# Startup ordering of the stacked query buffers and the row-maxima DMA in a hand-synchronised attention and FFN block

A Trainium2 kernel in raw Bass, reviewed for correctness before it was run.

## The reference

~~~python
import numpy as np
import jax
import jax.numpy as jnp
def _softmax(x, axis=-1):
    return jax.nn.softmax(x, axis=axis)
def _gelu(x):
    return jax.nn.gelu(x, approximate=True)
def _silu(x):
    return jax.nn.silu(x)
def _sigmoid(x):
    return jax.nn.sigmoid(x)
def _layernorm(x, axis=-1, eps=1e-05):
    m = jnp.mean(x, axis=axis, keepdims=True)
    v = jnp.var(x, axis=axis, keepdims=True)
    return (x - m) / jnp.sqrt(v + eps)
def _scatter_add(tgt, idx, src, axis=0):
    return tgt.at[idx].add(src)
def _segment_sum(src, seg, n):
    return jax.ops.segment_sum(src, seg, n)
kernel_name = 'mk_seq_postln_d1_jaxref_r8_047b36'
def setup_inputs(seed: int=0):
    np.random.seed(seed)
    _w = jnp.asarray
    def _L0_attn_setup():
        import jax, jax.numpy as jnp
        import numpy as np
        B, T, C = (4, 256, 128)
        NH = 16
        HS = C // NH
        key = jax.random.key(seed)
        k1, k2, k3, k4, k5 = jax.random.split(key, 5)
        s_in = 1.0 / np.sqrt(C)
        x = jax.random.normal(k1, (B, T, C), dtype=jnp.float32)
        w_attn = jax.random.normal(k2, (C, 3 * C), dtype=jnp.float32) * s_in
        b_attn = jnp.zeros((3 * C,), dtype=jnp.float32)
        w_proj = jax.random.normal(k3, (C, C), dtype=jnp.float32) * s_in
        b_proj = jnp.zeros((C,), dtype=jnp.float32)
        return {'x': x, 'w_attn': w_attn, 'b_attn': b_attn, 'w_proj': w_proj, 'b_proj': b_proj}
    _L0_attn_in = _L0_attn_setup()
    def _L0_ffn_setup():
        import jax, jax.numpy as jnp
        import numpy as np
        DIM = 128
        def _reference_tuple_inner(x, W_r, W_k, W_v, mu_r, mu_k):
            B, T, C = x.shape
            x_prev = jnp.concatenate([jnp.zeros((B, 1, C), x.dtype), x[:, :-1, :]], axis=1)
            xr = mu_r * x + (1.0 - mu_r) * x_prev
            xk = mu_k * x + (1.0 - mu_k) * x_prev
            r = jax.nn.sigmoid(jnp.einsum('btc,dc->btd', xr, W_r))
            k = jnp.einsum('btc,dc->btd', xk, W_k)
            k_act = jnp.square(jax.nn.relu(k))
            out = r * jnp.einsum('btc,dc->btd', k_act, W_v)
            new_state = x[:, -1, :]
            return (out, new_state)
        key = jax.random.key(seed)
        ks = jax.random.split(key, 6)
        B, T, C = (8, 256, DIM)
        x = jax.random.normal(ks[0], (B, T, C), dtype=jnp.float32)
        s = 1.0 / np.sqrt(C)
        W_r = jax.random.uniform(ks[1], (C, C), jnp.float32, -s, s)
        W_k = jax.random.uniform(ks[2], (C, C), jnp.float32, -s, s)
        W_v = jax.random.uniform(ks[3], (C, C), jnp.float32, -s, s)
        mu_r = jax.random.uniform(ks[4], (C,), jnp.float32)
        mu_k = jax.random.uniform(ks[5], (C,), jnp.float32)
        return {'x': x, 'W_r': W_r, 'W_k': W_k, 'W_v': W_v, 'mu_r': mu_r, 'mu_k': mu_k}
    _L0_ffn_in = _L0_ffn_setup()
    _d = {'L0_attn_x': _L0_attn_in['x'], 'L0_attn_w_attn': _L0_attn_in['w_attn'], 'L0_attn_b_attn': _L0_attn_in['b_attn'], 'L0_attn_w_proj': _L0_attn_in['w_proj'], 'L0_attn_b_proj': _L0_attn_in['b_proj'], 'L0_ffn_W_r': _L0_ffn_in['W_r'], 'L0_ffn_W_k': _L0_ffn_in['W_k'], 'L0_ffn_W_v': _L0_ffn_in['W_v'], 'L0_ffn_mu_r': _L0_ffn_in['mu_r'], 'L0_ffn_mu_k': _L0_ffn_in['mu_k']}
    _x0 = _d['L0_attn_x']
    _d['L0_attn_x'] = jax.random.normal(jax.random.fold_in(jax.random.key(seed), 1), (8, 512, 128), dtype=_x0.dtype)
    del _x0
    return _d
def reference(L0_attn_x, L0_attn_w_attn, L0_attn_b_attn, L0_attn_w_proj, L0_attn_b_proj, L0_ffn_W_r, L0_ffn_W_k, L0_ffn_W_v, L0_ffn_mu_r, L0_ffn_mu_k):
    def _L0_attn_ref(x, w_attn, b_attn, w_proj, b_proj):
        import jax, jax.numpy as jnp
        import numpy as np
        B, T, C = (4, 256, 128)
        NH = 16
        HS = C // NH
        Bsz, Tlen, Cdim = x.shape
        qkv = x @ w_attn + b_attn
        q, k, v = jnp.split(qkv, 3, axis=2)
        def heads(t):
            return t.reshape(Bsz, Tlen, NH, HS).transpose(0, 2, 1, 3)
        q, k, v = (heads(q), heads(k), heads(v))
        scale = 1.0 / np.sqrt(HS).astype(np.float32)
        att = jnp.einsum('bhqd,bhkd->bhqk', q, k) * scale
        causal = jnp.tril(jnp.ones((Tlen, Tlen), dtype=bool))
        att = jnp.where(causal, att, -jnp.inf)
        att = jax.nn.softmax(att, axis=-1)
        y = jnp.einsum('bhqk,bhkd->bhqd', att, v)
        y = y.transpose(0, 2, 1, 3).reshape(Bsz, Tlen, Cdim)
        return y @ w_proj + b_proj
    def _L0_ffn_ref(x, W_r, W_k, W_v, mu_r, mu_k):
        import jax, jax.numpy as jnp
        import numpy as np
        DIM = 128
        def _reference_tuple_inner(x, W_r, W_k, W_v, mu_r, mu_k):
            B, T, C = x.shape
            x_prev = jnp.concatenate([jnp.zeros((B, 1, C), x.dtype), x[:, :-1, :]], axis=1)
            xr = mu_r * x + (1.0 - mu_r) * x_prev
            xk = mu_k * x + (1.0 - mu_k) * x_prev
            r = jax.nn.sigmoid(jnp.einsum('btc,dc->btd', xr, W_r))
            k = jnp.einsum('btc,dc->btd', xk, W_k)
            k_act = jnp.square(jax.nn.relu(k))
            out = r * jnp.einsum('btc,dc->btd', k_act, W_v)
            new_state = x[:, -1, :]
            return (out, new_state)
        return _reference_tuple_inner(x, W_r, W_k, W_v, mu_r, mu_k)[0]
    x = L0_attn_x
    x = _layernorm(x + _L0_attn_ref(x, L0_attn_w_attn, L0_attn_b_attn, L0_attn_w_proj, L0_attn_b_proj), axis=-1)
    x = _layernorm(x + _L0_ffn_ref(x, L0_ffn_W_r, L0_ffn_W_k, L0_ffn_W_v, L0_ffn_mu_r, L0_ffn_mu_k), axis=-1)
    return x
_drawn_inputs = setup_inputs
def setup_inputs(seed=0):
    import zlib
    import numpy as np
    out = dict(_drawn_inputs(seed))
    spreads = {'L0_attn_b_attn': (0.0, 0.1), 'L0_attn_b_proj': (0.0, 0.1)}
    factors = {'L0_ffn_W_r': 3.02, 'L0_ffn_mu_r': 6.064}
    for name, (base, spread) in spreads.items():
        noise = np.random.default_rng([zlib.crc32(name.encode()), seed]).standard_normal(out[name].shape)
        drawn = base * np.exp(spread * noise) if base else spread * noise
        out[name] = jnp.asarray(drawn.astype(out[name].dtype))
    for name, factor in factors.items():
        out[name] = (out[name] * factor).astype(out[name].dtype)
    return out
~~~

## The kernel before

This version failed with a data race:

~~~text
RaceCondition: Single-core race (core 0)
WRITE(q_st1) without proper synchronization with prior op WRITE(q_st1) which is DVE instruction #12, but this WRITE is only synchronized with DVE instructions through #11. The current op is SDMA packets on HWDGE queue of SP (qSPDynamicHW) engines 0,1 (#29 on engine 0).
Prior Instruction I-4504 : DVE Memset out=[dt.uint32@q_st1_set:[[4096, 128], [1, 4096]]] mode=Const constant=0  update:S[consts_v]++1
Current Instruction I-90 :  SP DMACopy out=[dt.bfloat16@q_st1_set+393216:[[8192, 2], [512, 16], [1, 512]]] in=[dt.bfloat16@zero_b_set:[[512, 32], [1, 1], [1, 512]]] queue=qSPDynamicHW mode=Copy oob_is_err=True cce_op=AluOpType.bypass single_packet=False ant_dge_precooked=False  update:S[q_stacked]+=16
~~~

Parts that the change does not touch are left out, as marked.

~~~python
from contextlib import ExitStack
import concourse.bass as bass
from concourse import mybir
F32 = mybir.dt.float32
BF16 = mybir.dt.bfloat16
U32 = mybir.dt.uint32
ALU = mybir.AluOpType
ACT = mybir.ActivationFunctionType
P = 128
NB, T, C = 8, 512, 128
NH = 16
HD = C // NH
NT = T // P
HG = 4
SLOTS = NH // HG
SCALE = float(HD) ** -0.5
EPS = 1e-5
LOWEST = -3.4e38
MASKED = -1e30
Q_PARTS = (0, 0, 0, 1, 1, 2)
K_PARTS = (0, 1, 2, 0, 1, 0)
MAX_ROW = len(Q_PARTS) * HD
PAIRS = SLOTS // 2
VW = 32
PCOL = (0, 512, 1024, 896)
PW = 1280
EX_PAIR = ([(0, 1), (0, 3)], [(1, 0)], [(0, 0)], [(0, 2), (1, 2)], [(1, 1), (1, 3)])
MX_PAIR = ([(0, 2)], [(0, 3)], [(1, 3)], [(0, 0), (1, 0)], [(1, 2)], [(0, 1), (1, 1)])
EX_FILLS = [[(2 * p + h, t) for h, t in fill] for p in range(HG // 2) for fill in EX_PAIR]
MX_FILLS = [[(2 * p + h, t) for h, t in fill] for p in range(HG // 2) for fill in MX_PAIR]
EX_UNITS, MX_UNITS = len(EX_FILLS), len(MX_FILLS)
STEPS = MX_UNITS
NO_EX = (7, 8)
EX_AT = {step: u for u, step in enumerate(s for s in range(STEPS) if s not in NO_EX)}
PV_AT = {1: 0, 3: 1, 7: 2, 9: 3}
PE_AT = {"maxT0": 2, "xT": 4, "q": 7, "k": 10, "Y1": 12, "maxT1": 16, "ynT": 17, "proj": 20, "v": 23, "maxT2": 26,
         "x1T": 30, "Y0": 35, "kT": 38, "maxT3": 41, "r": 42, "kv": 44}
ACT_AT = {"maxT0": 2, "xT": 4, "q": 6, "sums1": 9, "k": 11, "q_mid": 12, "k_mid": 15, "maxT1": 16, "ynT": 16, "norm2":
          20, "norm2b": 23, "v": 25, "maxT2": 26, "share0": 31, "share1": 32, "sums0": 33, "share2": 36, "share3": 37,
          "kT": 38, "maxT3": 40, "r": 41}
DVE_AT = {"aggregates2": 0, "q": 10, "Y1": 11, "k": 12, "add1": 20, "stats1": 22, "stats1b": 22, "aggregates1": 23,
          "norm1b": 26, "norm1": 27, "Y0": 35, "gated": 44, "add2": 46, "stats2": 47, "stats2b": 47}
POOL_AT = {"deviations2": 0, "residual": 1, "q_low": 2, "k_low": 3, "deviations1": 6, "mix1": 7, "mix0": 9, "squares":
           9}
MX_BANKS = 3
EX_BANKS = 2
def head_of(g, h):
    return h * SLOTS + g
SHARED_ORDER = sorted(PE_AT, key=PE_AT.get)
HEAD_ORDER = "xT q k v wT bp maxT3".split()
TAIL_ORDER = ["Y1"]
SHARED_BANK = dict.fromkeys("maxT0 xT q Y1 maxT1 proj v maxT2 Y0 kT maxT3 kv wT".split(), 0) | \
# ... lines 53 to 69 left out
SHARED_USES = shared_uses()
LOOP_FROM, LOOP_TO = 2, 6
# ... lines 72 to 84 left out
def block_kernel(nc, x, w_attn, b_attn, w_proj, b_proj, W_r, W_k, W_v, mu_r, mu_k, out):
    with ExitStack() as ctx:
        def sb(name, shape, dt=F32):
            return ctx.enter_context(nc.sbuf_tensor(name, shape, dt))
        def sem(name):
            return ctx.enter_context(nc.semaphore(name))
# ... lines 91 to 96 left out
        w_q = sb("w_q", [P, C])
        w_k = sb("w_k", [P, C])
        w_o = sb("w_o", [P, C])
        w_ffn = sb("w_ffn", [P, 3, C])
        w_ffnT = sb("w_ffnT", [P, 3, C])
        b_q = sb("b_q", [P, 1])
        b_k = sb("b_k", [P, 1])
        b_v = sb("b_v", [P, 1])
        b_v_wide = sb("b_v_wide", [P, P])
        b_o = sb("b_o", [P, C])
        b_out = sb("b_out", [P, C])
        mu = [sb(f"mu{i}", [P, 1]) for i in range(2)]
        mu_rest = [sb(f"mu_rest{i}", [P, 1]) for i in range(2)]
        exponent = sb("exponent", [P, NT])
        x_in = [sb(f"x_in{i}", [P, NT, C]) for i in range(2)]
        x_res = [sb(f"x_res{i}", [P, NT, C]) for i in range(2)]
        xT = sb("xT", [P, T])
        q_part = sb("q_part", [P, 3, T], BF16)
        k_part = sb("k_part", [P, 3, T], BF16)
        q_rest = sb("q_rest", [P, T])
        k_rest = sb("k_rest", [P, T])
        q_st = [sb(f"q_st{i}", [P, NH, T], BF16) for i in range(2)]
        k_st = [sb(f"k_st{i}", [P, NH, T], BF16) for i in range(2)]
        vals = [sb(f"vals{i}", [P, NT, NH, VW]) for i in range(2)]
        yn = sb("yn", [P, NT, C])
        ynT = sb("ynT", [P, T])
        h1 = sb("h1", [P, NT, C])
        x1 = sb("x1", [P, NT, C])
        mix_cur = [sb(f"mix_cur{i}", [P, T]) for i in range(2)]
        mix_prev = [sb(f"mix_prev{i}", [P, T]) for i in range(2)]
        mixT = [sb(f"mixT{i}", [P, T]) for i in range(2)]
        gate = sb("gate", [P, NT, C])
        relu = sb("relu", [P, T])
        kact = sb("kact", [P, T])
        gated = sb("gated", [P, NT, C])
        h2 = sb("h2", [P, NT, C])
        o_sb = sb("o_sb", [P, NT, C])
        stats = [sb(f"stats{i}", [P, NT, 6]) for i in range(2)]
        mv = [sb(f"mv{i}", [P, NT, 2]) for i in range(2)]
        var_eps = [sb(f"var_eps{i}", [P, NT]) for i in range(2)]
        rstd = [sb(f"rstd{i}", [P, NT]) for i in range(2)]
        neg_mean = sb("neg_mean", [P, NT])
        shift = sb("shift", [P, NT])
        m_max = [sb(f"m_max{i}", [P, NT, HG]) for i in range(2)]
        masked = [sb(f"masked{i}", [P, T]) for i in range(len(MX_PAIR))]
        m_part = sb("m_part", [P, NT, 2, HG], BF16)
        m_rows = sb("m_rows", [2 * HG, T], BF16)
        probs = [sb(f"probs{i}", [P, HG, PW]) for i in range(2)]
        yT = sb("yT", [P, T])
        rden = sb("rden", [P, NT, HG, 2])
        def bank_of(name):
            return ctx.enter_context(nc.psum_tensor(name, [P, T], F32))
        mx_ps = [bank_of(f"mx_ps{i}") for i in range(MX_BANKS)]
        ex_ps = [bank_of(f"ex_ps{i}") for i in range(EX_BANKS)]
        pv_ps = bank_of("pv_ps")
        sh_ps = [bank_of(f"sh_ps{i}") for i in range(2)]
        w_in_loaded, w_loaded = sem("w_in_loaded"), sem("w_loaded")
        b_qk_loaded, vecs_loaded = sem("b_qk_loaded"), sem("vecs_loaded")
        xin_loaded = [sem(f"xin_loaded{i}") for i in range(2)]
        xres_loaded = [sem(f"xres_loaded{i}") for i in range(2)]
        consts_g = sem("consts_g")
        mask_ready = sem("mask_ready")
        consts_v = sem("consts_v")
        ones_stacked = [sem(f"ones_stacked{i}") for i in range(2)]
        q_stacked, k_stacked = sem("q_stacked"), sem("k_stacked")
        rows_stacked = sem("rows_stacked")
        mx_full, mx_read = sem("mx_full"), sem("mx_read")
        ex_full, exp_done = sem("ex_full"), sem("exp_done")
        m_hi, m_parts = sem("m_hi"), sem("m_parts")
        causal = sem("causal")
        pv_done, yT_done, rden_done = sem("pv_done"), sem("yT_done"), sem("rden_done")
        sh_full = [sem(f"sh_full{i}") for i in range(2)]
        sh_read = [sem(f"sh_read{i}") for i in range(2)]
        high = [sem("q_high"), sem("k_high")]
        mid = [sem("q_mid"), sem("k_mid")]
        low = [sem("q_low"), sem("k_low")]
        xres_ready = sem("xres_ready")
        bn = [sem("bn1"), sem("bn2")]
        mean_var = [sem("mean_var1"), sem("mean_var2")]
        var_ready = [sem("var_ready1"), sem("var_ready2")]
        rstd_ready = [sem("rstd_ready1"), sem("rstd_ready2")]
        neg_mean_ready, shift_ready = sem("neg_mean_ready"), sem("shift_ready")
        x1_done, o_done, h2_done = sem("x1_done"), sem("o_done"), sem("h2_done")
        key_shares, mixed = sem("key_shares"), sem("mixed")
        kact_done = sem("kact_done")
        stored = sem("stored")
        yn_half, ynT_half, proj_half = sem("yn_half"), sem("ynT_half"), sem("proj_half")
        ynT_copied, h1_half, x1T_half = sem("ynT_copied"), sem("h1_half"), sem("x1T_half")
        prev_half, mixed_half, kT_half = sem("prev_half"), sem("mixed_half"), sem("kT_half")
        relu_half = sem("relu_half")
        kact_half, r_half, gate_half = sem("kact_half"), sem("r_half"), sem("gate_half")
        kv_half, gated_half, h2_half = sem("kv_half"), sem("gated_half"), sem("h2_half")
        passed_v, passed_g, passed_s, passed_a = sem("passed_v"), sem("passed_g"), sem("passed_s"), sem("passed_a")
        x_d = x.rearrange("b (t p) c -> b p t c", p=P)
        out_d = out.rearrange("b (t p) c -> b p t c", p=P)
        Q_DMAS = 16 * (len(Q_PARTS) + 1)
        K_DMAS = 16 * len(K_PARTS)
        def fixed(b):
            return isinstance(b, int)
        def has_prev(b):
            return not fixed(b) or b >= 1
        def has_next(b):
            return not fixed(b) or b <= NB - 2
        def exists(b, g):
            return not fixed(b) or 0 <= SLOTS * b + g < NB * SLOTS
        def over_sequences(eng, body):
            for b in range(LOOP_FROM):
                body(b, b % 2)
            with eng.Fori(LOOP_FROM // 2, LOOP_TO // 2) as i:
                for par in range(2):
                    body(i * 2 + par, par)
            for b in range(LOOP_TO, NB):
                body(b, b % 2)
        def ex_bank(b, g, u):
            deep = fixed(b) and b == NB - 1 and g >= SLOTS - 2
            banks = ex_ps + mx_ps if deep else ex_ps
            before = EX_BANKS if deep and g == SLOTS - 2 and u < EX_BANKS else len(banks)
            return banks[u % len(banks)], before
        def wait_full(eng, name, b):
            i = SHARED_BANK[name]
            wait(eng, sh_full[i], shared_use(name, b))
            return sh_ps[i], sh_read[i]
        def wait_read(eng, name, b):
            wait(eng, sh_read[SHARED_BANK[name]], shared_use(name, b))
        ynT_ps = x1T_ps = kv_ps = [mx_ps[0], ex_ps[0]]
        proj_ps = kT_ps = [mx_ps[1], ex_ps[1]]
        r_ps = [mx_ps[2], pv_ps]
        HALF = T // 2
        half_tiles = lambda half: range(half * NT // 2, (half + 1) * NT // 2)
        half_cols = lambda half: slice(half * HALF, (half + 1) * HALF)
        in_bank = lambda t: slice(t * P % HALF, t * P % HALF + P)
        block = ctx.enter_context(nc.Block())
        @block.sync
        def _(sp):
            def stack(which, part, b, par):
                if part == 0:
                    wait_apart(sp, exp_done, (b - 1) * (SLOTS * EX_UNITS), passed_s)
                if which == 0 and part == 0:
                    sp.dma_start(q_st[par][MAX_ROW:MAX_ROW + 2, :, :], zero_b[:, :]).then_inc(q_stacked, 16)
                st, part_of, sem_of = ((q_st[par], q_part, q_stacked), (k_st[par], k_part, k_stacked))[which]
                wait(sp, (high, mid, low)[part][which], b + 1)
                for band, band_part in enumerate((Q_PARTS, K_PARTS)[which]):
                    if band_part == part:
                        sp.dma_start(st[band * HD:(band + 1) * HD, :, :], part_of[:, part, :]).then_inc(sem_of, 16)
            def store(b):
                wait(sp, o_done, b * NT + NT)
                sp.dma_start(out_d[b], o_sb[:, :, :]).then_inc(stored, 16)
            sp.dma_start(x_in[0][:, :, :], x_d[0]).then_inc(xin_loaded[0], 16)
            sp.dma_start(w_in[:, :], w_attn).then_inc(w_in_loaded, 16)
            sp.dma_start(b_q[:, :], b_attn[0:C].rearrange("(h d a) -> d h a", d=HD, a=1),
                         allow_slow_non_contiguous=True).then_inc(b_qk_loaded, 16)
            sp.dma_start(b_k[:, :], b_attn[C:2 * C].rearrange("(h d a) -> d h a", d=HD, a=1),
                         allow_slow_non_contiguous=True).then_inc(b_qk_loaded, 16)
            for w, wd in enumerate((W_r, W_k, W_v)):
                sp.dma_start(w_ffn[:, w, :], wd).then_inc(w_loaded, 16)
            sp.dma_start(w_o[:, :], w_proj).then_inc(w_loaded, 16)
            sp.dma_start(b_v[:, :], b_attn[2 * C:3 * C].rearrange("(p a) -> p a", a=1)).then_inc(vecs_loaded, 16)
            sp.dma_start(b_o[:, :], b_proj.partition_broadcast(P)).then_inc(vecs_loaded, 16)
            for i, m in enumerate((mu_r, mu_k)):
                sp.dma_start(mu[i][:, :], m.rearrange("(p a) -> p a", a=1)).then_inc(vecs_loaded, 16)
            sp.wait_ge(consts_g, 5)
            sp.dma_start(k_st[0][MAX_ROW:MAX_ROW + 2, :, :], neg_one[:, :]).then_inc(ones_stacked[0], 16)
            sp.wait_ge(consts_v, 4)
            for part in range(3):
                for which in range(2):
                    stack(which, part, 0, 0)
            sp.dma_start(x_in[1][:, :, :], x_d[1]).then_inc(xin_loaded[1], 16)
            sp.wait_ge(consts_g, 11)
            sp.dma_start(k_st[1][MAX_ROW:MAX_ROW + 2, :, :], neg_one[:, :]).then_inc(ones_stacked[1], 16)
            def body(b, par):
                for g in range(SLOTS):
                    if g == 0:
                        if not fixed(b) or b >= 2:
                            wait_read(sp, "proj", b - 1)
                        sp.dma_start(x_res[par][:, :, :], x_d[b]).then_inc(xres_loaded[par], 16)
                    if g == 0 and has_next(b):
                        for part in range(2):
                            for which in range(2):
                                stack(which, part, b + 1, 1 - par)
                    elif g == 1 and has_next(b):
                        for which in range(2):
                            stack(which, 2, b + 1, 1 - par)
                    if g == 2 and (not fixed(b) or b >= 2):
                        store(b - 2)
                    if g == 3 and (not fixed(b) or b + 2 < NB):
                        wait_read(sp, "xT", b - 1)
                        sp.dma_start(x_in[par][:, :, :], x_d[b + 2]).then_inc(xin_loaded[par], 16)
            over_sequences(sp, body)
            store(NB - 2)
            for half in range(2):
                tiles = half_tiles(half)
                sp.wait_ge(o_done, (NB - 1) * NT + tiles.stop)
                sp.dma_start(out_d[NB - 1][:, tiles.start:tiles.stop, :], o_sb[:, tiles.start:tiles.stop, :]
                             ).then_inc(stored, 16)
            sp.wait_ge(stored, 16 * (NB + 1))
        @block.tensor
        def _(pe):
            mm = pe.matmul
            def bank(name, b):
                i = SHARED_BANK[name]
                wait(pe, sh_read[i], shared_use(name, b) - 1)
                return sh_ps[i], sh_full[i]
            def transpose4(name, b, src):
                ps, full = bank(name, b)
                for t in range(NT):
                    last = pe.transpose(ps[:, t * P:(t + 1) * P], src(t), ident[:, :])
                last.then_inc(full, 1)
            def product4(name, b, lhs, rhs):
                ps, full = bank(name, b)
                for t in range(NT):
                    last = mm(ps[:, t * P:(t + 1) * P], lhs[:, t * P:(t + 1) * P], rhs, start=True, stop=True)
                last.then_inc(full, 1)
            def product(name, b, lhs, rhs):
                ps, full = bank(name, b)
                mm(ps[:, :], lhs, rhs, start=True, stop=True).then_inc(full, 1)
            def x_transposed(step_b, b, par):
                wait(pe, xin_loaded[par], (b // 2 + 1) * 16 if fixed(b) else (b - par) * 8 + 16)
                transpose4("xT", step_b, lambda t: x_in[par][:, t, :])
            def queries(step_b):
                wait_read(pe, "xT", step_b)
                product("q", step_b, w_q[:, :], xT[:, :])
            def keys(step_b):
                product("k", step_b, w_k[:, :], xT[:, :])
            def values(step_b):
                product4("v", step_b, xT, w_in[:, 2 * C:3 * C])
            def maxima(b, par, g, u):
                if g == 0 and u == 0:
                    wait(pe, q_stacked, b * Q_DMAS + Q_DMAS)
                    wait(pe, k_stacked, b * K_DMAS + K_DMAS)
                wait(pe, mx_read, b * (SLOTS * MX_UNITS) + (g * MX_UNITS + u - MX_BANKS + 1))
                ps, at = mx_ps[u % MX_BANKS], 0
                for h, t in MX_FILLS[u]:
                    n, hd = (t + 1) * P, head_of(g, h)
                    last = mm(ps[:, at:at + n], q_st[par][:, hd, t * P:(t + 1) * P], k_st[par][:, hd, 0:n],
                              start=True, stop=True)
                    at += n
                last.then_inc(mx_full, 1)
            def logits(b, par, g, u):
                if u == 0:
                    wait(pe, rows_stacked, b * (SLOTS * 16) + (g * 16 + 16))
                (ps, before), at = ex_bank(b, g, u), 0
                wait(pe, exp_done, b * (SLOTS * EX_UNITS) + (g * EX_UNITS + u - before + 1))
                if ps in mx_ps:
                    wait(pe, mx_read, NB * SLOTS * MX_UNITS)
                for h, t in EX_FILLS[u]:
                    n, hd = T - t * P, head_of(g, h)
                    last = mm(ps[:, at:at + n], k_st[par][:, hd, t * P:(t + 1) * P], q_st[par][:, hd, t * P:T],
                              start=True, stop=True)
                    at += n
                last.then_inc(ex_full, 1)
            def max_transposed(name, step_b, b, g):
                wait(pe, m_parts, b * SLOTS + (g + 1))
                ps, full = bank(name, step_b)
                for t in range(NT):
                    last = mm(ps[0:2 * HG, t * P:(t + 1) * P], m_part[:, t, :, :], ident_b[:, :],
                              start=True, stop=True)
                last.then_inc(full, 1)
            def weighted_values(b, par, g, t):
                wait(pe, causal, b * (SLOTS * 2 * NT) + (g * 2 * NT + NT + t + 1))
                if t == 0 and g % 2 == 0:
                    wait(pe, yT_done, b * PAIRS + g // 2)
                if t == 0 and g == 0:
# ... lines 359 to 388 left out
            x_transposed(-1, 0, 0)
            pe.wait_ge(consts_v, 3)
            queries(-1)
            keys(-1)
# ... lines 393 to 397 left out
            last.then_inc(full, 1)
            pe.wait_ge(consts_v, 5)
            ps, full = bank("bp", -1)
            mm(ps[:, 0:C], b_v_wide[:, :], w_o[:, :], start=True, stop=True).then_inc(full, 1)
# ... lines 402 to 419 left out
                                maxima(b + 1, 1 - par, g - 2, step)
                        if step in PV_AT and exists(b, g - 1):
                            if g:
                                weighted_values(b, par, g - 1, PV_AT[step])
                            else:
                                weighted_values(b - 1, 1 - par, SLOTS - 1, PV_AT[step])
                        at = g * STEPS + step
                        if at == PE_AT[f"maxT{g}"] and exists(b, g + 1):
                            max_transposed(f"maxT{g}", b, b, g + 1)
                        if at == PE_AT["Y0"]:
                            back_to_rows("Y0", b, b, 0)
                        if has_next(b):
                            if at == PE_AT["xT"]:
                                x_transposed(b, b + 1, 1 - par)
                            if at == PE_AT["q"]:
                                queries(b)
                            if at == PE_AT["k"]:
                                keys(b)
                            if at == PE_AT["v"]:
                                values(b)
                        if has_prev(b):
                            if at == PE_AT["Y1"]:
                                back_to_rows("Y1", b, b - 1, 1)
                            if at == PE_AT["ynT"]:
                                attention_transposed(b)
                            if at == PE_AT["proj"]:
                                project(b)
                            if at == PE_AT["x1T"]:
                                x1_transposed(b, b - 1)
                            if at == PE_AT["kT"]:
                                ffn_in(b, b - 1)
                            if at == PE_AT["r"]:
                                ffn_gate(b, b - 1)
                            if at == PE_AT["kv"]:
                                ffn_out(b, b - 1)
            over_sequences(pe, body)
            last_b = NB - 1
            for t in range(NT):
                weighted_values(last_b, last_b % 2, SLOTS - 1, t)
            back_to_rows("Y1", NB, last_b, 1)
            for half in range(2):
                pe.wait_ge(yn_half, half + 1)
                for t in half_tiles(half):
                    last = pe.transpose(ynT_ps[half][:, in_bank(t)], yn[:, t, :], ident[:, :])
                last.then_inc(ynT_half, 1)
            for half in range(2):
                pe.wait_ge(ynT_copied, half + 1)
                for t in half_tiles(half):
                    last = mm(proj_ps[half][:, in_bank(t)], ynT[:, t * P:(t + 1) * P], w_o[:, :], start=True, stop=True)
                last.then_inc(proj_half, 1)
            for half in range(2):
                pe.wait_ge(x1_done, last_b * NT + half_tiles(half).stop)
                for t in half_tiles(half):
                    last = pe.transpose(x1T_ps[half][:, in_bank(t)], x1[:, t, :], ident[:, :])
                last.then_inc(x1T_half, 1)
            for half in range(2):
                cols = half_cols(half)
                pe.wait_ge(mixed_half, 2 * half + 1)
                mm(kT_ps[half][:, 0:HALF], w_ffnT[:, 1, :], mixT[1][:, cols], start=True, stop=True
                   ).then_inc(kT_half, 1)
                pe.wait_ge(mixed_half, 2 * half + 2)
                for t in half_tiles(half):
                    last = mm(r_ps[half][:, in_bank(t)], mixT[0][:, t * P:(t + 1) * P], w_ffnT[:, 0, :],
                              start=True, stop=True)
                last.then_inc(r_half, 1)
            for half in range(2):
                pe.wait_ge(kact_half, half + 1)
                for t in half_tiles(half):
                    last = mm(kv_ps[half][:, in_bank(t)], kact[:, t * P:(t + 1) * P], w_ffnT[:, 2, :],
                              start=True, stop=True)
                last.then_inc(kv_half, 1)
        @block.scalar
        def _(act):
            def copy(name, b, dst, cols=T):
                ps, read = wait_full(act, name, b)
                act.activation(dst, ps[0:dst.shape[0], 0:cols], ACT.Copy).then_inc(read, 1)
            def exps(b, g, u):
                if u == 0:
                    wait(act, pv_done, b * SLOTS + (g - 1))
                wait(act, ex_full, b * (SLOTS * EX_UNITS) + (g * EX_UNITS + u + 1))
                src = ex_bank(b, g, u)[0][:, :]
                (h, t), *more = EX_FILLS[u]
                if (h + 1, t) in more:
                    src = src.rearrange("p (h q) -> p h q", h=2)
                    dst = probs[g % 2][:, h:h + 2, PCOL[t]:PCOL[t] + T - t * P]
                else:
                    dst = probs[g % 2][:, h, PCOL[t]:PCOL[t] + T]
                act.activation(dst, src, ACT.Exp, scale=SCALE).then_inc(exp_done, 1)
            def max_rows(name, step_b, n):
                wait(act, rows_stacked, n * 16)
                copy(name, step_b, m_rows[:, :])
            def stack_maxima(b, par, g, step_b, name):
                if g == 0:
                    wait_apart(act, q_stacked, b * Q_DMAS + 16, passed_a)
                wait_read(act, name, step_b)
                first = head_of(g, 0)
                act.dma_start(q_st[par][MAX_ROW:MAX_ROW + 2, first::SLOTS, :],
                              m_rows[:, :]).then_inc(rows_stacked, 16)
            def sums(b, j):
                wait(act, pv_done, b * SLOTS + (2 * j + 2))
                if j == 1:
                    wait_full(act, "Y0", b)
                elif has_prev(b):
                    wait_full(act, "Y1", b)
                act.activation(yT[:, :], pv_ps[:, :], ACT.Copy).then_inc(yT_done, 1)
            q_and_k = (("q", q_part, q_rest, b_q), ("k", k_part, k_rest, b_k))
            def highs(i, step_b, b):
                name, part, _, bias = q_and_k[i]
                wait(act, (q_stacked, k_stacked)[i], b * (Q_DMAS, K_DMAS)[i])
                ps, _ = wait_full(act, name, step_b)
                act.activation(part[:, 0, :], ps[:, :], ACT.Identity, bias=bias[:, 0:1]).then_inc(high[i], 1)
            def mids(i, step_b, b):
                name, part, rest, _ = q_and_k[i]
                wait_read(act, name, step_b)
                act.activation(part[:, 1, :], rest[:, :], ACT.Copy).then_inc(mid[i], 1)
            def values(step_b, b, par):
                wait(act, pv_done, b * SLOTS - SLOTS)
                ps, read = wait_full(act, "v", step_b)
                dst = vals[par][:, :, :, :].rearrange("p t (i s) w -> p (t i) s w", s=2)
                src = ps[:, :].rearrange("p (i s d) -> p i s d", s=2, d=HD)
                for s in range(2):
                    last = act.activation(dst[:, :, s, s * HD:(s + 1) * HD], src[:, :, s, :], ACT.Copy)
                last.then_inc(read, 1)
            def share(i, step_b, b):
                wait(act, mixed, b * 2)
                ps, read = wait_full(act, "x1T", step_b)
                m = 1 - i // 2
                if i % 2 == 0:
                    act.activation(mix_cur[m][:, :], ps[:, :], ACT.Copy, scale=mu[m][:, 0:1])
                else:
                    act.activation(mix_prev[m][:, 1:T], ps[:, 0:T - 1], ACT.Copy, scale=mu_rest[m][:, 0:1]
                                   ).then_inc(key_shares if i == 1 else read, 1)
            def ffn_normed(b, tiles):
                wait(act, stored, b * 16)
                wait(act, shift_ready, b + 1)
                for t in tiles:
                    act.activation(o_sb[:, t, :], h2[:, t, :], ACT.Identity, scale=rstd[1][:, t:t + 1],
                                   bias=shift[:, t:t + 1]).then_inc(o_done, 1)
            def rectify(step_b):
                ps, read = wait_full(act, "kT", step_b)
                act.activation(relu[:, :], ps[:, :], ACT.Relu).then_inc(read, 1)
            def gates(step_b):
                ps, read = wait_full(act, "r", step_b)
                act.activation(gate[:, :, :], ps[:, :].rearrange("p (t c) -> p t c", t=NT), ACT.Tanh, scale=0.5
                               ).then_inc(read, 1)
            copy("xT", -1, xT[:, :])
            act.wait_ge(b_qk_loaded, 32)
            highs(0, -1, 0)
            highs(1, -1, 0)
            mids(0, -1, 0)
            mids(1, -1, 0)
            act.wait_ge(consts_g, 10)
            values(-1, 0, 0)
            copy("wT", -1, w_ffnT[:, :, :].rearrange("p w c -> p (w c)"), 3 * C)
            max_rows("maxT3", -1, 0)
            stack_maxima(0, 0, 0, -1, "maxT3")
            act.wait_ge(consts_g, 14)
            act.wait_ge(consts_v, 7)
            def body(b, par):
                for g in range(SLOTS):
                    for step in range(STEPS):
                        if step in EX_AT:
                            exps(b, g, EX_AT[step])
                        at = g * STEPS + step
                        if at == ACT_AT[f"maxT{g}"] and exists(b, g + 1):
                            max_rows(f"maxT{g}", b, b * SLOTS + (g + 1))
                        if at == ACT_AT[f"maxT{g}"] + 1 and exists(b, g + 1):
                            if g < SLOTS - 1:
                                stack_maxima(b, par, g + 1, b, f"maxT{g}")
                            else:
                                stack_maxima(b + 1, 1 - par, 0, b, f"maxT{g}")
                        if not fixed(b) or b >= 2:
                            if at == ACT_AT["norm2"]:
                                ffn_normed(b - 2, (0, 1))
                            if at == ACT_AT["norm2b"]:
                                ffn_normed(b - 2, (2, 3))
                        if at == ACT_AT["sums0"]:
                            sums(b, 0)
                        if at == ACT_AT["sums1"] and has_prev(b):
                            sums(b - 1, 1)
                        if has_next(b):
                            if at == ACT_AT["xT"]:
                                copy("xT", b, xT[:, :])
                            for i, name in enumerate(("q", "k")):
                                if at == ACT_AT[name]:
                                    highs(i, b, b + 1)
# ... lines 606 to 642 left out
        def _(dve):
            def reduce_maxima(b, g, u):
                wait_apart(dve, mx_full, b * (SLOTS * MX_UNITS) + (g * MX_UNITS + u + 1), passed_v)
                at = 0
                for h, t in MX_FILLS[u]:
# ... lines 648 to 683 left out
            def aggregates(i, b):
                wait(dve, rstd_ready[i], b)
                wait_apart(dve, bn[i], b * NT + NT, passed_v)
                for t in range(NT):
                    dve.bn_aggr(mv[i][:, t, :], stats[i][:, t, :]).then_inc(mean_var[i], 1)
# ... lines 689 to 721 left out
            def ffn_aggregates(b):
                aggregates(1, b)
            dve.memset(q_st[0][:, 0:NH // 2, :].bitcast(U32), 0).then_inc(consts_v, 1)
            dve.wait_ge(w_in_loaded, 16)
            for i, w in enumerate((w_q, w_k)):
                dve.tensor_copy(w[:, :].rearrange("p (d h) -> p d h", d=HD),
                                w_in[:, i * C:(i + 1) * C].rearrange("p (h d) -> p d h", d=HD)).then_inc(consts_v, 1)
            dve.memset(q_st[0][:, NH // 2:NH, :].bitcast(U32), 0).then_inc(consts_v, 1)
            dve.wait_ge(vecs_loaded, 64)
            dve.tensor_copy(b_v_wide[:, :], b_v[:, 0:1].to_broadcast([P, P])).then_inc(consts_v, 1)
            for i in range(2):
                dve.tensor_scalar(mu_rest[i][:, :], mu[i][:, :], -1.0, 1.0, ALU.mult, ALU.add).then_inc(consts_v, 1)
            dve.wait_ge(b_qk_loaded, 32)
            rests(0, -1, 0)
            rests(1, -1, 0)
            for i, (part, rest) in enumerate(((q_part, q_rest), (k_part, k_rest))):
                dve.wait_ge(mid[i], 1)
                dve.tensor_tensor(part[:, 2, :], rest[:, :], part[:, 1, :], ALU.subtract).then_inc(low[i], 1)
            dve.memset(q_st[1][:, :, :].bitcast(U32), 0).then_inc(consts_v, 1)
            ps, read = wait_full(dve, "bp", -1)
            dve.tensor_tensor(b_out[:, :], ps[:, 0:C], b_o[:, :], ALU.add).then_inc(read, 1)
# ... lines 743 to 857 left out
        def _(pool):
            def zero_behind(b, g, pair):
                wait_apart(pool, exp_done, b * (SLOTS * EX_UNITS) + (g * EX_UNITS + 5 * pair + 5), passed_g)
                for t in range(NT):
                    blocks = probs[g % 2][:, 2 * pair:2 * pair + 2, PCOL[t]:PCOL[t] + P]
# ... lines 863 to 872 left out
            def deviations(i, b):
                wait(pool, mean_var[i], b * NT + NT)
                wait_apart(pool, (x1_done, o_done)[i], b * NT, passed_g)
                pool.tensor_scalar(var_eps[i][:, :], mv[i][:, :, 1], EPS, None, ALU.add).then_inc(var_ready[i], 1)
                if i == 1:
# ... lines 878 to 965 left out
_INS = ["L0_attn_x", "L0_attn_w_attn", "L0_attn_b_attn", "L0_attn_w_proj", "L0_attn_b_proj",
        "L0_ffn_W_r", "L0_ffn_W_k", "L0_ffn_W_v", "L0_ffn_mu_r", "L0_ffn_mu_k"]
def kernel(**inputs):
# ... lines 969 to 974 left out
    for name in _INS:
        a = _np.ascontiguousarray(inputs[name])
        arrays[f"in_{name}_dram"] = a
        args.append(nc.dram_tensor(f"in_{name}_dram", a.shape, _mybir.dt.from_np(a.dtype), kind="ExternalInput").ap())
    shape = inputs["L0_attn_x"].shape
    args.append(nc.dram_tensor("out_0_dram", shape, _mybir.dt.float32, kind="ExternalOutput").ap())
# ... lines 981 to 984 left out
~~~

## The change

The stacked query buffers are zeroed once by VectorE. For each sequence, SP then clears the two maxima rows by DMA and fills the bands from the split query parts. The change makes SP wait for the memset of the second buffer before the main loop touches it. It also drops ACT's own wait on `q_stacked` before the maxima rows are written, because the path through TensorE and VectorE already implies it, and retires the semaphore that went with it.

~~~diff
--- before.py
+++ after.py
@@ -185,9 +185,9 @@
         prev_half, mixed_half, kT_half = sem("prev_half"), sem("mixed_half"), sem("kT_half")
         relu_half = sem("relu_half")
         kact_half, r_half, gate_half = sem("kact_half"), sem("r_half"), sem("gate_half")
         kv_half, gated_half, h2_half = sem("kv_half"), sem("gated_half"), sem("h2_half")
-        passed_v, passed_g, passed_s, passed_a = sem("passed_v"), sem("passed_g"), sem("passed_s"), sem("passed_a")
+        passed_v, passed_g, passed_s = sem("passed_v"), sem("passed_g"), sem("passed_s")
         x_d = x.rearrange("b (t p) c -> b p t c", p=P)
         out_d = out.rearrange("b (t p) c -> b p t c", p=P)
         Q_DMAS = 16 * (len(Q_PARTS) + 1)
         K_DMAS = 16 * len(K_PARTS)
@@ -262,8 +262,9 @@
                     stack(which, part, 0, 0)
             sp.dma_start(x_in[1][:, :, :], x_d[1]).then_inc(xin_loaded[1], 16)
             sp.wait_ge(consts_g, 11)
             sp.dma_start(k_st[1][MAX_ROW:MAX_ROW + 2, :, :], neg_one[:, :]).then_inc(ones_stacked[1], 16)
+            sp.wait_ge(consts_v, 8)
             def body(b, par):
                 for g in range(SLOTS):
                     if g == 0:
                         if not fixed(b) or b >= 2:
@@ -508,10 +509,8 @@
             def max_rows(name, step_b, n):
                 wait(act, rows_stacked, n * 16)
                 copy(name, step_b, m_rows[:, :])
             def stack_maxima(b, par, g, step_b, name):
-                if g == 0:
-                    wait_apart(act, q_stacked, b * Q_DMAS + 16, passed_a)
                 wait_read(act, name, step_b)
                 first = head_of(g, 0)
                 act.dma_start(q_st[par][MAX_ROW:MAX_ROW + 2, first::SLOTS, :],
                               m_rows[:, :]).then_inc(rows_stacked, 16)
~~~

## The check

The check is the build for the chip, then a run in the instruction-level simulator with its race detector on. The run must end, and the outputs must be finite and agree with the reference within bounds. The ways it can end:

A. it passes
B. a data race: two accesses to the same memory (SBUF, PSUM or DRAM) that nothing orders, a PSUM bank conflict among them
C. a semaphore race: a wait that different increments can meet, or an increment or clear that is not ordered with a wait and can change what the wait sees
D. deadlock or hang: instructions wait on each other for ever, whether the build finds the cycle, the simulator stops, or the run times out
E. NaN or inf turns up in an output or on the way
F. wrong values: finite, but they differ from the reference by more than the check allows
G. a read of memory that was never written or still holds another tile's data, or an access out of bounds
H. the build refuses the kernel: no space, an operand or instruction that the hardware rules do not allow, or a check of the builder such as low-precision accumulation
I. the chip stops the program with an error

## The review, before the run

**Reported race, q_st[1] memset against the zero DMA.** The `consts_v` increments in DVE order are:
- first half of q_st[0]: 1
- `w_q` and `w_k`: 2 and 3
- second half of q_st[0]: 4
- `b_v_wide`: 5
- `mu_rest`: 6 and 7
- `memset(q_st[1])`: 8

All come from one in-order engine, so `sp.wait_ge(consts_v, 8)` covers exactly that memset. It precedes every SP write to q_st[1]. PE inherits the order through `q_stacked`. Closed.

**Deadlock from the new wait.** Before the memset, DVE needs weights, biases, the q and k products and `mid`. SP has issued everything these need before it waits. No cycle.

**Removed ACT wait.** The maxima-row DMA must follow the zero DMA and the maxima matmuls that read the zeros.
- `maxima(b, par, 0, 0)` waits for `q_stacked` at `b * Q_DMAS + Q_DMAS`.
- Its results pass through `mx_full`, DVE, `m_parts`, `max_transposed` and `sh_full` to ACT's copy, then `wait_read`.

The removed wait is therefore redundant, provided PE's wait really proves that all seven DMAs of sequence b landed. No other use of `passed_a` is visible.

**Reuse of q_st[par].** Clearing for b waits for `exp_done` at `(b - 1) * 40`. That covers the logits of b-2 and, through `rows_stacked`, ACT's row DMAs. Safe.

**Counting on `q_stacked`: least trusted.** `Q_DMAS` is 16 * 7 = 112. The zero DMA is the only one of the seven issued before `wait(sp, high, ...)`. The other six follow `high`, and ACT's `highs` waits for `q_stacked` at `b * Q_DMAS`, so those six are held behind the previous sequence.

The zero DMA is held only by `wait_apart(sp, exp_done, (b - 1) * (SLOTS * EX_UNITS), passed_s)`:
- For b >= 2 this suffices. All exps of b-2 being done means PE is past `maxima(b-1, ., 0, 0)`, which waited for all of b-1's DMAs.
- For b = 1 the threshold is 0, so it holds nothing.

At startup SP therefore issues the six band DMAs of sequence 0, then `x_in[1]`, the `neg_one` rows, the new wait and `x_res`. Then it issues the zero DMA of sequence 1, also with `.then_inc(q_stacked, 16)`. SP never waits on `q_stacked`, and neither does the DVE path to `consts_v` 8.

PE's first `wait(pe, q_stacked, 112)` can thus be met by six of sequence 0's DMAs plus sequence 1's zero DMA (96 + 16), with the `low` band still in flight.

Being on one queue does not help. The Trainium skill's DMA page says completion is not FIFO per issuing engine. It also says a HWDGE copy on k engines gets its other 16 - k increments at once. The tool message shows the zero DMA on engines 0 and 1 only, so 14 of its 16 can arrive immediately. The same page warns against two in-flight DMAs sharing a semaphore.

The new wait gives about 4.3 µs of delay (4096 uint32 elements at 0.96 GHz), not an order. Twelve 128 KB band copies, each on eight engines, may still be queued then. A detector working on order should report that this wait can be met by different increments. It could instead surface as a data race on q_st[0].

**Other semaphores.** `k_stacked` has no early DMA. `rows_stacked` is serialised by its waits, and so is `stored` up to the last two half stores, which are covered by the one wait for the total, `16 * (NB + 1)`. `xin_loaded` and `xres_loaded` are split by parity.

**Shapes.** The zero copy moves 32*512 = 2*16*512 elements and the row copy 8*512 = 2*4*512. Both fit.

**Numerics and uninitialised reads.** Query rows 50 to 127 are zeroed. The k_st memsets and PE's `ones_stacked` waits lie in omitted lines, leaving some residual risk of B. Nothing in the arithmetic changes.

Chances: A 27%, B 13%, C 50%, D 3%, E 1%, F 3%, G 1%, H 2%, I 0%.

Forecast: C

## The result

The version failed with a semaphore race.

~~~text
SemaphoreRace: SP (I-91) increments semaphore 113:q_stacked from 112 to 128 and is not ordered after PE (I-328)'s wait for it >= 112, which can be met by SP (I-67) (incremented it to 16), SP (I-69) (incremented it to 32), SP (I-70) (incremented it to 48), SP (I-71) (incremented it to 64), SP (I-77) (incremented it to 80), SP (I-78) (incremented it to 96), SP (I-83) (incremented it to 112) and also by SP (I-69) (incremented it to 32), SP (I-70) (incremented it to 48), SP (I-71) (incremented it to 64), SP (I-77) (incremented it to 80), SP (I-78) (incremented it to 96), SP (I-83) (incremented it to 112) and this update: on hardware the wait may pass after either.
~~~

## The repair

A later version passed the same check. Against the failing version:

~~~diff
--- before.py
+++ after.py
@@ -225,22 +225,22 @@
         half_tiles = lambda half: range(half * NT // 2, (half + 1) * NT // 2)
         half_cols = lambda half: slice(half * HALF, (half + 1) * HALF)
         in_bank = lambda t: slice(t * P % HALF, t * P % HALF + P)
         block = ctx.enter_context(nc.Block())
         @block.sync
         def _(sp):
             def stack(which, part, b, par):
                 if part == 0:
                     wait_apart(sp, exp_done, (b - 1) * (SLOTS * EX_UNITS), passed_s)
+                st, part_of, sem_of = ((q_st[par], q_part, q_stacked), (k_st[par], k_part, k_stacked))[which]
+                wait(sp, (high, mid, low)[part][which], b + 1)
                 if which == 0 and part == 0:
                     sp.dma_start(q_st[par][MAX_ROW:MAX_ROW + 2, :, :], zero_b[:, :]).then_inc(q_stacked, 16)
-                st, part_of, sem_of = ((q_st[par], q_part, q_stacked), (k_st[par], k_part, k_stacked))[which]
-                wait(sp, (high, mid, low)[part][which], b + 1)
                 for band, band_part in enumerate((Q_PARTS, K_PARTS)[which]):
                     if band_part == part:
                         sp.dma_start(st[band * HD:(band + 1) * HD, :, :], part_of[:, part, :]).then_inc(sem_of, 16)
             def store(b):
                 wait(sp, o_done, b * NT + NT)
                 sp.dma_start(out_d[b], o_sb[:, :, :]).then_inc(stored, 16)
             sp.dma_start(x_in[0][:, :, :], x_d[0]).then_inc(xin_loaded[0], 16)
             sp.dma_start(w_in[:, :], w_attn).then_inc(w_in_loaded, 16)
             sp.dma_start(b_q[:, :], b_attn[0:C].rearrange("(h d a) -> d h a", d=HD, a=1),
~~~

## Why

**The count.** `Q_DMAS = 16 * (len(Q_PARTS) + 1)` is 112: six band copies and one zero copy per sequence. PE's first use of the queries waits for `q_stacked` at `b * Q_DMAS + Q_DMAS`, which is 112 for b = 0. That is I-328. The `maxima` call that makes it lies in lines left out, but the threshold fits only b = 0.

**Who may add to the semaphore before that wait.** In `stack`, the zero copy stood above the line `wait(sp, (high, mid, low)[part][which], b + 1)`. Its only hold inside `stack` was `wait_apart(sp, exp_done, (b - 1) * (SLOTS * EX_UNITS), passed_s)`. For b = 1 the threshold is 0 * 40 = 0.

Counting SP's instructions in code order from I-67 gives:
- I-67: zero copy of sequence 0.
- I-69 to I-71: three `high` query bands. I-77 and I-78: two `mid` bands. I-83: the `low` band. The key bands and the waits fill the gaps up to I-85.
- I-86: `x_in[1]`. I-87: wait for `consts_g`. I-88: the `neg_one` copy. I-89: `sp.wait_ge(consts_v, 8)`.
- I-90: `x_res`. I-91: zero copy of sequence 1.

Nothing is left between I-90 and I-91, so the zero threshold evidently produced no SP instruction there. In the version before, the same copy was I-90; the added wait accounts for the shift by one.

**The message.** No wait of SP on this path looks at PE's wait for 112 or at `q_stacked`. `consts_v` reaches 8 on DVE without passing through either. So I-91's 16 can arrive while one of the first seven copies is outstanding: 6 * 16 + 16 = 112. The tool prints the set that lacks I-67.

The hazard was already in the version before the change. Its run stopped at the data race on `q_st1`, and the next report shown is this one.

**The repair.** It moves the `high` wait above the zero copy. The copy for sequence 1 now needs `q_high` at 2.
- That increment comes from ACT's `highs(0, 0, 1)`, which first waits for `q_stacked` at 112.
- It then waits for the "q" bank that PE fills in `queries(0)`, in the body and after PE's own wait at the head of its stream.

The eighth increment is thus ordered after both waits for 112. For later sequences the same chain gives the same order. This is a real ordering, so it cures the fault and does not just silence the check.

Moving the `st, part_of, sem_of` line emits no instruction. Removing ACT's wait and `passed_a` has no part in this message. `sp.wait_ge(consts_v, 8)` answers the earlier data race. The diff shown leaves it alone, and whether it is still needed after the repair is not settled.

Also not settled: whether the tool would have named other missing copies than I-67, and whether the removed ACT wait for `b * Q_DMAS + 16` would have been reported too (not run).

## On a chip

The wait can pass early: "DMA: Bandwidth & Descriptors" in the Trainium skill says a wait can pass early when two DMAs in flight share a semaphore, and that a copy on k engines gets 16 - k of its increments at once; the first message puts the zero copy on engines 0 and 1, so 14 of 16 could arrive on issue. How often the timing would allow it is not shown by any run.

## The review in hindsight

The review forecast C and gave the mechanism. The deciding step was "For b = 1 the threshold is 0, so it holds nothing", joined to the sum "(96 + 16)". It did not let the newly added wait count as an order on `q_stacked`; it called that wait a delay only.

It differs from the tool in one detail. It pictured "the `low` band still in flight", while the printed alternative lacks I-67, the zero copy of sequence 0. Any of the seven can be the late one by the same arithmetic, so this changes nothing in the conclusion.

Its check of `highs` pointed to the repair as well: the six bands were already held behind the previous sequence by `high`, and only the zero copy stood above that wait.

## What to carry to other kernels

When several DMAs of one round add to one counting semaphore, check that no increment of the next round can be issued before every wait of this round has passed, unless its issuer has itself waited for this round's full count or is ordered after another engine's wait for it, and test the first rounds with real numbers, where a threshold such as `(b - 1) * 40` falls to 0. One early copy placed above the wait that holds its siblings can be enough to break the count. A wait on an unrelated semaphore that only makes the copy later is not an order. Issuing both rounds on one queue does not help, since DMA completion is not in issue order.
